# A change to a kernel

A Trainium2 kernel in Tile. Each change is traced through the code before it is run; then its result is given, and at the end why.

## The kernel

This version passes the check below. Parts that the changes do not touch are left out, as marked.

~~~python
from contextlib import ExitStack
import concourse.bass as bass
import concourse.tile as tile
from concourse import mybir
from concourse._compat import with_exitstack
from concourse.masks import make_identity
F32 = mybir.dt.float32
I32 = mybir.dt.int32
AF = mybir.ActivationFunctionType
ALU = mybir.AluOpType
AX = mybir.AxisListType
PSUM = bass.MemoryType.PSUM
DRAM = bass.MemoryType.DRAM
P = 128
H = W = 64
HW = H * W
HP = WP = H + 2
TAPS = 9
NT = HW // P
CH = 512
NCH = HW // CH
TPC = CH // P
TH = NT // 2
NQ = HP * WP // P
TQ = 4
MARGIN = WP + 1
NE = 4
TOPK = 2
GN_EPS = 1e-5
BN_EPS = 1e-5
REACH = 2
NR = 2 * REACH + 1
PR, PC = 8, 16
NRB, NCB = H // PR, W // PC
WR, WC = PR + 2 * REACH, PC + 2 * REACH
UR, UC = WR + 2, WC + 2
# ... lines 37 to 44 stand in the diff
def deform_moe_conv(
    ctx: ExitStack,
    tc: tile.TileContext,
    x: bass.AP,
    off_w: bass.AP,
    off_b: bass.AP,
    dw: bass.AP,
    db: bass.AP,
    gamma: bass.AP,
    beta: bass.AP,
    gate_w: bass.AP,
    gate_b: bass.AP,
    gate_bias: bass.AP,
    expert_w: bass.AP,
    expert_b: bass.AP,
    shared_w: bass.AP,
    shared_b: bass.AP,
    out: bass.AP,
):
    nc = tc.nc
    B = x.shape[0]
    const = ctx.enter_context(tc.tile_pool(name="const", bufs=1))
    small = ctx.enter_context(tc.tile_pool(name="small", bufs=2))
    dram = ctx.enter_context(tc.tile_pool(name="dram", bufs=1, space=DRAM))
    ps_s = ctx.enter_context(tc.tile_pool(name="ps_s", bufs=1, space=PSUM))
    gsel = const.tile([P, 32, 4], F32, name="gsel")
    nc.gpsimd.memset(gsel, 0.25)
    nc.gpsimd.affine_select(
        out=gsel, in_=gsel, compare_op=ALU.is_ge, fill=0.0, base=0,
        pattern=[[-4, 32], [0, 4]], channel_multiplier=1,
    )
    nc.gpsimd.affine_select(
        out=gsel, in_=gsel, compare_op=ALU.is_ge, fill=0.0, base=3,
        pattern=[[4, 32], [0, 4]], channel_multiplier=-1,
    )
    gsel = gsel.rearrange("p a b -> p (a b)")
    nhalf = const.tile([P, 1], F32, name="nhalf")
    nc.gpsimd.memset(nhalf, -0.5)
    db_sb = const.tile([P, 1], F32, name="db_sb")
    gamma_sb = const.tile([P, 1], F32, name="gamma_sb")
# ... lines 85 to 92 stand in the diff
        nc.gpsimd.tensor_tensor(dst, ve, nhalf, ALU.pow)
    def group_affine(stats, scale=None, shift=None):
        mv = small.tile([P, 2], F32, name="mv")
        nc.vector.bn_aggr(mv, stats)
        pm = ps_s.tile([P, 4], F32, name="pm", tag="pss")
        nc.tensor.matmul(pm[:, 0:1], lhsT=gsel, rhs=mv[:, 0:1], start=True, stop=True)
        d = small.tile([P, 1], F32, name="d")
        nc.vector.tensor_tensor(d, mv[:, 0:1], pm[:, 0:1], ALU.subtract)
        e = small.tile([P, 1], F32, name="e")
        nc.vector.scalar_tensor_tensor(e, d, d, mv[:, 1:2], ALU.mult, ALU.add)
        pv = ps_s.tile([P, 4], F32, name="pv", tag="pss")
        nc.tensor.matmul(pv[:, 0:1], lhsT=gsel, rhs=e, start=True, stop=True)
        gm = small.tile([P, 1], F32, name="gm")
        nc.vector.tensor_tensor(gm, mv[:, 0:1], d, ALU.subtract)
        if scale is None:
            scale = small.tile([P, 1], F32, name="scale")
            shift = small.tile([P, 1], F32, name="shift")
        rsqrt(scale, pv[:, 0:1], GN_EPS)
        nc.vector.scalar_tensor_tensor(shift, gm, -1.0, scale, ALU.mult, ALU.mult)
        pooled = small.tile([P, 1], F32, name="pooled")
        nc.vector.tensor_tensor(pooled, d, scale, ALU.mult)
        return scale, shift, pooled
    def clear_border(t):
        nc.gpsimd.memset(t[:, 0, :], 0.0)
        nc.gpsimd.memset(t[:, HP - 1, :], 0.0)
        nc.gpsimd.memset(t[:, 1 : HP - 1, 0:1], 0.0)
        nc.gpsimd.memset(t[:, 1 : HP - 1, WP - 1 : WP], 0.0)
    def padded(pool, name):
        t = pool.tile([P, HP, WP], F32, name=name)
# ... lines 122 to 355 stand in the diff
                nc.scalar.copy(zs[i][:, 3 * ky * P : 3 * (ky + 1) * P], pz)
            def s_part(i, ky, py):
                t, r = patches[i]
                b, h, c = blocks[t]
                lo, hi = row_range(h * NRB // 2 + r, ky)
                s = ap4.tile([P, 3, WR, WC], F32, name="s")
                first = PR * r + REACH - ky
                nc.vector.tensor_tensor(
                    s[:, :, lo:hi, :],
# ... lines 365 to 371 stand in the diff
                    k = 3 * ky + kx
                    cl, ch = col_range(c, kx)
                    nc.tensor.matmul(
                        py[:, lo - ky + 2 : hi - ky + 2, cl - kx + 2 : ch - kx + 2],
                        lhsT=zs[i][:, k * P : (k + 1) * P],
                        rhs=s[:, kx, lo:hi, cl:ch],
                        start=(k == 0), stop=(k == TAPS - 1),
                        skip_group_check=True,
                    )
            def collect(i, py):
                t, r = patches[i]
                b, h, c = blocks[t]
# ... lines 384 to 436 stand in the diff
            a2 = st.enter_context(tc.tile_pool(name="g2", bufs=2))
            gp = st.enter_context(tc.tile_pool(name="gp", bufs=8))
            ap4 = st.enter_context(tc.tile_pool(name="ap4", bufs=4))
            gdram = st.enter_context(tc.tile_pool(name="gdram", bufs=1, space=DRAM))
            ps_o = st.enter_context(tc.tile_pool(name="ps_o", bufs=1, space=PSUM))
            ps_x = st.enter_context(tc.tile_pool(name="ps_x", bufs=1, space=PSUM))
            ps_t = st.enter_context(tc.tile_pool(name="ps_t", bufs=2, space=PSUM))
            ps_y = st.enter_context(tc.tile_pool(name="ps_y", bufs=2, space=PSUM))
            ident = a1.tile([P, P], F32, name="ident")
            make_identity(nc, ident)
            offw_sb = a1.tile([P, TAPS, 27], F32, name="offw_sb")
            nc.sync.dma_start(out=offw_sb, in_=off_w)
            pad = padded(a1, "pad")
            nc.sync.dma_start(
                out=pad[:, 1 : H + 1, 1 : W + 1], in_=x[0].rearrange("c (h w) -> c h w", w=W)
            )
            base = a1.tile([P, NT, 27], F32, name="base")
            gi = a1.tile([P, NT, 3, 3], I32, name="gi", tag="fl_i")
            bb = a1.tile([P, 27], F32, name="bb")
            nc.sync.dma_start(out=bb, in_=off_b.partition_broadcast(P))
            for half in range(2):
                rows = slice(64 * half, 64 * half + 64)
                nc.gpsimd.iota(
                    gi[rows], pattern=[[2, NT], [1, 3], [0, 3]], base=half - 1, channel_multiplier=0
                )
            nc.vector.tensor_copy(base[:, :, 0:9], gi.rearrange("p t a b -> p t (a b)"))
            gj = a1.tile([P, NT, 3, 3], I32, name="gj", tag="fl_i")
            for half in range(2):
                rows = slice(64 * half, 64 * half + 64)
                nc.gpsimd.iota(
                    gj[rows], pattern=[[0, NT], [0, 3], [1, 3]], base=-1, channel_multiplier=1
# ... lines 468 to 470 left out
            nc.vector.tensor_tensor(
                base, base, bb.unsqueeze(1).to_broadcast([P, NT, 27]), ALU.add
            )
            tables = [gdram.tile([MARGIN + HP * WP, 4 * P], F32, name=f"table{i}") for i in range(2)]
            views = [t.rearrange("r (s c) -> r s c", c=P) for t in tables]
            rest = HP * WP - NQ * P
            zeros = a1.tile([MARGIN, P], F32, name="zeros")
            nc.gpsimd.memset(zeros, 0.0)
            for v in views:
                for s in range(4):
                    nc.sync.dma_start(out=v[:MARGIN, s, :], in_=zeros)
                    r0 = MARGIN + NQ * P - s // 2 * WP - s % 2
                    end = MARGIN + HP * WP
                    nc.sync.dma_start(out=v[r0 : r0 + rest, s, :], in_=zeros[:rest])
                    if r0 + rest < end:
                        nc.sync.dma_start(out=v[r0 + rest : end, s, :], in_=zeros[: end - r0 - rest])
            dw_sb = a1.tile([P, TAPS, P], F32, name="dw_sb")
            nc.sync.dma_start(out=dw_sb, in_=dw)
            def prepare(b, made):
                inside = pad[:, 1 : H + 1, 1 : W + 1]
                if b:
                    nc.sync.dma_start(out=inside, in_=x[b].rearrange("c (h w) -> c h w", w=W))
                yield
                stats = small.tile([P, NCH, 6], F32, name="stats")
                for c in range(NCH):
                    nc.vector.bn_stats(stats[:, c, :], pad[:, 1 + 8 * c : 9 + 8 * c, 1 : W + 1])
                scale, shift, _ = group_affine(stats)
                for c in range(NCH):
                    part = pad[:, 1 + 8 * c : 9 + 8 * c, 1 : W + 1]
                    nc.scalar.activation(part, part, AF.Identity, bias=shift, scale=scale)
                yield
                wts = a2.tile([P, NT, TAPS, 4], F32, name="wts")
                idx = a2.tile([P, NT, TAPS], I32, name="idx")
                for h in range(2):
                    po = ps_o.tile([P, TH, 27], F32, name="po")
                    for c in range(TH // TPC):
                        pc = ps_o.tile([27, CH], F32, name="pc")
                        r = 8 * (h * (TH // TPC) + c)
                        for k in range(TAPS):
                            ky, kx = divmod(k, 3)
                            nc.tensor.matmul(
                                pc,
                                lhsT=offw_sb[:, k, :],
                                rhs=pad[:, r + ky : r + ky + 8, kx : kx + W],
                                start=(k == 0),
                                stop=(k == TAPS - 1),
                            )
                        oc = a2.tile([27, CH], F32, name="oc", bufs=1)
                        nc.scalar.copy(oc, pc)
# ... lines 520 to 525 left out
                    om = a1.tile([P, TH, 27], F32, name="om")
# ... lines 527 to 530 left out
                    nc.vector.tensor_scalar(pos, pos, -1.0, float(H), ALU.max, ALU.min)
                    fl_i = a1.tile([P, TH, 18], I32, name="fl_i")
                    nc.vector.tensor_copy(fl_i, pos)
                    fl = a1.tile([P, TH, 18], F32, name="fl")
                    nc.vector.tensor_copy(fl, fl_i)
                    up = a1.tile([P, TH, 18], F32, name="up")
                    nc.vector.tensor_tensor(up, fl, pos, ALU.is_gt)
                    nc.vector.tensor_tensor(fl, fl, up, ALU.subtract)
                    nc.vector.tensor_scalar(fl, fl, float(H - 1), None, ALU.min)
                    nc.vector.tensor_tensor(pos, pos, fl, ALU.subtract)
                    nc.vector.tensor_scalar(up, pos, -1.0, 1.0, ALU.mult, ALU.add)
                    lin = a1.tile([P, TH, TAPS], F32, name="lin")
                    nc.vector.scalar_tensor_tensor(
                        lin, fl[:, :, 0:9], float(WP), fl[:, :, 9:18], ALU.mult, ALU.add
                    )
                    nc.vector.tensor_scalar(idx[:, ts, :], lin, float(MARGIN + WP + 1), None, ALU.add)
                    wy = a1.tile([P, TH, 18], F32, name="wy")
                    nc.vector.tensor_tensor(wy[:, :, 0:9], up[:, :, 0:9], msk, ALU.mult)
                    nc.vector.tensor_tensor(wy[:, :, 9:18], pos[:, :, 0:9], msk, ALU.mult)
                    for s in range(4):
                        dy, dx = divmod(s, 2)
                        nc.vector.tensor_tensor(
# ... lines 553 to 555 left out
                            ALU.mult,
                        )
                made[b] = (wts, idx)
                v = views[b % 2]
                flat = pad.rearrange("p h w -> p (h w)")
                for q in range(0, NQ, TQ):
                    n = min(TQ, NQ - q)
                    tq = a2.tile([P, TQ, P], F32, name="tq")
                    for q4 in range(0, n, 4):
                        n4 = min(4, n - q4)
                        px = ps_x.tile([P, 4, P], F32, name="px")
                        for j in range(n4):
                            f = (q + q4 + j) * P
                            nc.tensor.transpose(px[:, j, :], flat[:, f : f + P], ident)
                        nc.scalar.copy(tq[:, q4 : q4 + n4, :], px[:, :n4, :])
                    for s in range(4):
                        r0 = MARGIN + q * P - s // 2 * WP - s % 2
                        nc.sync.dma_start(
                            out=v[r0 : r0 + n * P, s, :].rearrange("(j p) c -> p j c", p=P),
                            in_=tq[:, :n, :],
                        )
                    yield
            def sample(b, wts, idx, between):
                for g in range(NCH):
                    py = ps_y.tile([P, CH], F32, name="py")
                    for k in range(TAPS):
                        pt = ps_t.tile([P, TPC, P], F32, name="pt")
                        for j in range(TPC):
                            t = g * TPC + j
                            quad = gp.tile([P, 4 * P], F32, name="quad")
                            nc.gpsimd.indirect_dma_start(
                                out=quad,
                                out_offset=None,
                                in_=tables[b % 2],
                                in_offset=bass.IndirectOffsetOnAxis(ap=idx[:, t, k : k + 1], axis=0),
                            )
                            acc = ap4.tile([P, P], F32, name="acc")
                            nc.scalar.activation(
                                acc, quad[:, 0:P], AF.Copy, scale=wts[:, t, k, 0:1]
                            )
                            for s in range(1, 4):
                                nc.vector.scalar_tensor_tensor(
                                    acc, quad[:, s * P : (s + 1) * P], wts[:, t, k, s : s + 1], acc,
                                    ALU.mult, ALU.add,
                                )
                            nc.tensor.transpose(pt[:, j, :], acc, ident)
                        val = ap4.tile([P, CH], F32, name="val", bufs=2)
                        nc.scalar.copy(val, pt.rearrange("p j c -> p (j c)"))
                        nc.tensor.matmul(
                            py, lhsT=dw_sb[:, k, :], rhs=val, start=(k == 0), stop=(k == TAPS - 1)
                        )
                    y = a2.tile([P, CH], F32, name="yg")
                    nc.scalar.activation(y, py, AF.Identity, bias=db_sb)
                    nc.vector.bn_stats(ystats[:, b * NCH + g, :], y)
                    nc.sync.dma_start(out=ydram[b][:, g * CH : (g + 1) * CH], in_=y)
                    next(between, None)
                    next(between, None)
            made = {}
            for _ in prepare(0, made):
                pass
            for b in range(B):
                between = prepare(b + 1, made) if b + 1 < B else iter(())
# ... lines 618 to 629 stand in the diff
    rsqrt(yscale, ymv[:, 1:2], BN_EPS)
    nc.vector.tensor_tensor(yscale, yscale, gamma_sb, ALU.mult)
    yshift = const.tile([P, 1], F32, name="yshift")
    nc.vector.tensor_tensor(yshift, ymv[:, 0:1], yscale, ALU.mult)
    nc.vector.tensor_tensor(yshift, beta_sb, yshift, ALU.subtract)
    with ExitStack() as st:
        b1 = st.enter_context(tc.tile_pool(name="b1", bufs=1))
        b2 = st.enter_context(tc.tile_pool(name="b2", bufs=2))
        ps_c = st.enter_context(tc.tile_pool(name="ps_c", bufs=4, space=PSUM))
        gw_sb = b1.tile([P, NE], F32, name="gw_sb")
        nc.sync.dma_start(out=gw_sb, in_=gate_w)
        gb_sb = b1.tile([P, NE], F32, name="gb_sb")
        nc.sync.dma_start(out=gb_sb, in_=gate_b.partition_broadcast(P))
        gbias_sb = b1.tile([P, NE], F32, name="gbias_sb")
        nc.sync.dma_start(out=gbias_sb, in_=gate_bias.partition_broadcast(P))
        eb_sb = b1.tile([P, NE], F32, name="eb_sb")
        nc.sync.dma_start(out=eb_sb, in_=expert_b)
        sb_sb = b1.tile([P, 1], F32, name="sb_sb")
        nc.sync.dma_start(out=sb_sb, in_=shared_b)
        sw_sb = b1.tile([P, TAPS, P], F32, name="sw_sb")
        ew_sb = b1.tile([P, NE, TAPS, P], F32, name="ew_sb")
        lower = b1.tile([P, NE, NE], F32, name="lower")
        nc.gpsimd.memset(lower, 1.0)
        nc.gpsimd.affine_select(
            out=lower, in_=lower, compare_op=ALU.is_gt, fill=0.0, base=0,
            pattern=[[1, NE], [-1, NE]], channel_multiplier=0,
        )
        pad2 = padded(b1, "pad2")
        def residual(b):
            x1 = b1.tile([P, HW], F32, name="x1", bufs=3)
            stats = small.tile([P, NCH, 6], F32, name="stats")
            for c in range(NCH):
                cs = slice(c * CH, (c + 1) * CH)
                if c % 2 == 0:
                    xt = b2.tile([P, 2 * CH], F32, name="xt")
                    nc.sync.dma_start(out=xt, in_=x[b, :, c * CH : (c + 2) * CH])
                    nc.sync.dma_start(
                        out=x1[:, c * CH : (c + 2) * CH], in_=ydram[b][:, c * CH : (c + 2) * CH]
# ... lines 668 to 672 left out
                nc.scalar.activation(y, y, AF.Relu, bias=yshift, scale=yscale)
                nc.gpsimd.tensor_tensor(y, y, xt[:, c % 2 * CH : (c % 2 + 1) * CH], ALU.add)
                nc.vector.bn_stats(stats[:, c, :], y)
            scale, shift, pooled = group_affine(stats)
            pg = ps_s.tile([P, NE], F32, name="pg", tag="pss")
            nc.tensor.matmul(
                pg, lhsT=pooled.to_broadcast([P, P]), rhs=gw_sb, start=True, stop=True
            )
            score = small.tile([P, NE], F32, name="score")
            nc.vector.tensor_tensor(score, pg, gb_sb, ALU.add)
            nc.scalar.activation(score, score, AF.Sigmoid)
            biased = small.tile([P, NE], F32, name="biased")
            nc.vector.tensor_tensor(biased, score, gbias_sb, ALU.add)
            mine = biased.unsqueeze(2).to_broadcast([P, NE, NE])
            others = biased.unsqueeze(1).to_broadcast([P, NE, NE])
            ahead = small.tile([P, NE, NE], F32, name="ahead")
            nc.vector.tensor_tensor(ahead, others, mine, ALU.is_equal)
            nc.vector.tensor_tensor(ahead, ahead, lower, ALU.mult)
            more = small.tile([P, NE, NE], F32, name="more")
            nc.vector.tensor_tensor(more, others, mine, ALU.is_gt)
            nc.vector.tensor_tensor(ahead, ahead, more, ALU.add)
            rank = small.tile([P, NE], F32, name="rank")
            nc.vector.tensor_reduce(rank, ahead, AX.X, ALU.add)
            wd = small.tile([P, NE], F32, name="wd")
            nc.vector.scalar_tensor_tensor(
                wd, rank, TOPK - 0.5, score, ALU.is_lt, ALU.mult
            )
            tot = small.tile([P, 1], F32, name="tot")
            nc.vector.tensor_reduce(tot, wd, AX.X, ALU.add)
            nc.vector.reciprocal(tot, tot)
            nc.vector.tensor_scalar(wd, wd, tot, None, ALU.mult)
            wmix = b2.tile([P, TAPS, P], F32, name="wmix")
            for e in range(NE):
                nc.vector.scalar_tensor_tensor(
                    wmix, ew_sb[:, e], wd[:, e : e + 1], wmix if e else sw_sb, ALU.mult, ALU.add
                )
            mb = small.tile([P, NE], F32, name="mb")
            nc.vector.tensor_tensor(mb, eb_sb, wd, ALU.mult)
            bmix = small.tile([P, 1], F32, name="bmix")
            nc.vector.tensor_reduce(bmix, mb, AX.X, ALU.add)
            nc.vector.tensor_tensor(bmix, bmix, sb_sb, ALU.add)
            return x1, scale, shift, wmix, bmix
        todo = residual(0)
        for b in range(B):
            x1, scale, shift, wmix, bmix = todo
# ... lines 718 to 725 left out
            for c in range(NCH):
                pc = ps_c.tile([P, CH], F32, name="pc")
                for k in range(TAPS):
                    ky, kx = divmod(k, 3)
# ... lines 730 to 739 left out
def kernel(**inputs):
# ... lines 741 to 747 left out
    batch, ch, hh, ww = x.shape
    rows = list(range(0, 18, 2)) + list(range(1, 18, 2)) + list(range(18, 27))
# ... lines 750 to 752 left out
        ("off_w", taps(a["L0_off_w"])[rows].transpose(1, 2, 0)),
        ("off_b", a["L0_off_b"][rows].reshape(1, 27)),
        ("dw", taps(a["L0_w"]).transpose(1, 2, 0)),
# ... lines 756 to 785 left out
~~~

## The check

Each version is built for the chip and then run in the instruction-level simulator with its race detector on. The run must end, and the outputs must be finite and agree with the reference within bounds. A version can fail by a data race, a semaphore race, a deadlock, NaN or inf, wrong values, a read of memory that it has not written, or a refusal by the build. The simulator fills memory that was never written with NaN and refuses most reads of bytes that still belong to an earlier tile. Tile gives a tile its slot at its first write; tiles of one tag take their slots in the order in which the code first writes them, while other ready work may be reordered; a deadlock over slots is found when the kernel is built. The race detector takes semaphore waits and drains, with what follows from them, as order. Queue order serves between TensorE's matmuls and transposes, except in the row-tile case below; on another engine it does not order a compute instruction's write after an earlier compute instruction's read, whatever the distance. It also counts as data races, when nothing orders them, two engines on one PSUM bank and 32-partition quadrant, reads included; two matmuls from different row tiles of one tiling mode into one bank and quadrant; and two Pool instructions in which different Q7 cores both read or both write the same 16 partitions, the cores being counted from each operand's start partition. A wait on an engine's compute instruction covers its earlier compute instructions. Most reads of SBUF or PSUM bytes last written under another tensor's name are refused, padding included.

## Change 1, to the kernel above

~~~diff
--- before.py
+++ after.py
@@ -37,8 +37,8 @@
 ROWPAD = REACH + 1
 NQI = H + 2 * ROWPAD
 GSTEP = TAPS * WC
-GPITCH = (WR + 1) * GSTEP
-GBLOCK = 163840
+GROW = NR * GSTEP
+CARRY = 24
 HROWS = H // 2 + 2 * ROWPAD
 HSTEP = TAPS * HROWS
 @with_exitstack
@@ -85,8 +85,6 @@
     beta_sb = const.tile([P, 1], F32, name="beta_sb")
     ydram = [dram.tile([P, HW], F32, name=f"yd{b}") for b in range(B)]
     ystats = const.tile([P, B * NCH, 6], F32, name="ystats")
-    gnsc = const.tile([P, B], F32, name="gnsc")
-    gnsh = const.tile([P, B], F32, name="gnsh")
     def rsqrt(dst, var, eps):
         ve = small.tile([P, 1], F32, name="ve")
         nc.vector.tensor_scalar(ve, var, eps, None, ALU.add)
@@ -122,234 +120,196 @@
         clear_border(t)
         return t
     rowwise = [dram.tile([27, HW], F32, name=f"rowwise{b}") for b in range(B)]
-    colwise = [dram.tile([27, 2, W, H // 2], F32, name=f"colwise{b}") for b in range(B)]
-    y_table = [dram.tile([NCB * GBLOCK], F32, name=f"ytab{b}") for b in range(B)]
-    x_table = [dram.tile([2, NQI, NR, TAPS, HROWS], F32, name=f"xtab{b}") for b in range(B)]
-    wide = ctx.enter_context(ExitStack())
-    keep = wide.enter_context(tc.tile_pool(name="keep", bufs=1))
-    x_wts = [keep.tile([P, WC, TAPS, HROWS], F32, name=f"xwts{i}") for i in range(2)]
-    for t in x_wts:
-        nc.gpsimd.memset(t, 0.0)
-    zeros = x_wts[0].rearrange("p a b c -> p (a b c)")
+    colwise = [dram.tile([TAPS, W, H], F32, name=f"colwise{b}") for b in range(B)]
+    y_table = [dram.tile([NCB, NQI, GROW], F32, name=f"ytab{b}") for b in range(B)]
+    x_table = [dram.tile([2, NQI, NR * HSTEP], F32, name=f"xtab{b}") for b in range(B)]
     steps = const.tile([P, NR], F32, name="steps")
     for r in range(NR):
-        nc.gpsimd.memset(steps[:, r : r + 1], float(r - REACH))
+        nc.gpsimd.memset(steps[:, r : r + 1], float(REACH - r))
     ones_r = const.tile([P, 1], F32, name="ones_r")
     nc.gpsimd.memset(ones_r, 0.0)
     for j in range(4):
         nc.gpsimd.memset(ones_r[32 * j : 32 * j + 18], 1.0)
-    def displaced(pool, p):
-        ty = pool.tile([P, TAPS, W], F32, name="ty")
-        tx = pool.tile([P, TAPS, H], F32, name="tx")
-        tm = pool.tile([P, TAPS, W], F32, name="tm")
-        for i in range(2):
-            half = slice(64 * i, 64 * i + 64)
-            rows = rowwise[2 * p + i].rearrange("s (h w) -> h s w", w=W)
-            nc.sync.dma_start(out=tm[half], in_=rows[:, 18:27, :])
-            nc.sync.dma_start(out=ty[half], in_=rows[:, 0:9, :])
-            for h in range(2):
-                nc.sync.dma_start(
-                    out=tx[half, :, 32 * h : 32 * h + 32],
-                    in_=colwise[2 * p + i][9:18, h].rearrange("s w h -> w s h"),
-                )
-        nc.scalar.activation(tm, tm, AF.Sigmoid)
-        yield
-        for r in range(-REACH, REACH + 1):
-            gy = pool.tile([P, TAPS, W], F32, name="gy", bufs=2)
-            nc.scalar.activation(gy, ty, AF.Abs, bias=steps[:, REACH - r : REACH - r + 1])
-            nc.vector.tensor_scalar(gy, gy, 1.0, 1.0, ALU.min, ALU.subtract)
-            nc.vector.tensor_tensor(gy, gy, tm, ALU.mult)
-            hx = pool.tile([P, TAPS, H], F32, name="hx", bufs=2)
-            nc.scalar.activation(hx, tx, AF.Abs, bias=steps[:, REACH - r : REACH - r + 1])
-            nc.vector.tensor_scalar(hx, hx, 1.0, 1.0, ALU.min, ALU.subtract)
-            for i in range(2):
-                b = 2 * p + i
-                half = slice(64 * i, 64 * i + 64)
-                gyk = gy[half].rearrange("p (a b) w -> p a b w", a=3)
-                hxk = hx[half].rearrange("p (a b) w -> p a b w", a=3)
-                for kx in range(3):
-                    for c in range(NCB):
-                        lo, hi = col_range(c, kx)
-                        first = (
-                            c * GBLOCK + (r - 1 + ROWPAD) * GPITCH + (REACH - r) * GSTEP
-                            + kx * WC + lo
-                        )
-                        nc.sync.dma_start(
-                            out=bass.AP(
-                                tensor=y_table[b].tensor,
-                                offset=y_table[b].offset + first,
-                                ap=[[GPITCH, H], [GPITCH + 3 * WC, 3], [1, hi - lo]],
-                            ),
-                            in_=gyk[:, :, kx, PC * c - 1 - kx + lo : PC * c - 1 - kx + hi],
-                        )
-                    for h in range(2):
-                        q0 = kx - 1 + r + ROWPAD
-                        nc.sync.dma_start(
-                            out=x_table[b].rearrange("h q r (a b) n -> h q r a b n", a=3)[
-                                h, q0 : q0 + W, REACH - r, :, kx,
-                                (0 if h else ROWPAD) : (HROWS - ROWPAD if h else HROWS),
-                            ],
-                            in_=hxk[:, :, kx, (H - 35 if h else 0) : (H if h else 35)],
-                        )
-                yield
+    most = const.tile([P, B], F32, name="most")
+    count_i = const.tile([1, 1], I32, name="count_i")
     def row_range(r, ky):
         return max(0, 1 + ky - PR * r), min(WR, H - PR * r + 1 + ky)
     def col_range(c, kx):
         return max(0, 1 + kx - PC * c), min(WC, W - PC * c + 1 + kx)
-    with ExitStack() as st:
-        a1 = st.enter_context(tc.tile_pool(name="a1", bufs=1))
-        a2 = st.enter_context(tc.tile_pool(name="a2", bufs=2))
-        pads = [padded(a1, f"pad{i}") for i in range(4)]
-        ps_c = st.enter_context(tc.tile_pool(name="ps_c", bufs=4, space=PSUM))
-        offw_sb = a1.tile([P, TAPS, 32], F32, name="offw_sb")
-        nc.gpsimd.memset(offw_sb[:, :, 27:32], 0.0)
-        offb_sb = a1.tile([P, 1], F32, name="offb_sb")
-        nc.gpsimd.memset(offb_sb, 0.0)
-        most = a1.tile([P, B // 2], F32, name="most")
-        def norm(b):
-            xr = a2.tile([P, HW], F32, name="xr")
-            nc.sync.dma_start(out=xr, in_=x[b])
-            if b == 0:
-                nc.sync.dma_start(out=offw_sb[:, :, 0:27], in_=off_w)
-                for j in range(4):
-                    nc.sync.dma_start(
-                        out=offb_sb[32 * j : 32 * j + 27], in_=off_b.rearrange("a s -> s a")
-                    )
-            stats = small.tile([P, NCH, 6], F32, name="stats")
-            for c in range(NCH):
-                nc.vector.bn_stats(stats[:, c, :], xr[:, c * CH : (c + 1) * CH])
-            scale, shift, _ = group_affine(stats, gnsc[:, b : b + 1], gnsh[:, b : b + 1])
-            for c in range(NCH):
-                nc.scalar.activation(
-                    pads[b % 4][:, 1 + 8 * c : 9 + 8 * c, 1 : W + 1],
-                    xr[:, c * CH : (c + 1) * CH].rearrange("p (h w) -> p h w", w=W),
-                    AF.Identity, bias=shift, scale=scale,
-                )
-        def offsets(g):
-            omr = a1.tile([P, HW // 2], F32, name="omr")
-            omc = a1.tile([P, W, H // 2], F32, name="omc")
-            for c in range(4):
-                pc = ps_c.tile([P, CH], F32, name="pc")
-                for k in range(TAPS):
-                    ky, kx = divmod(k, 3)
-                    for j in range(4):
-                        r = 32 * (j % 2) + 8 * c + ky
-                        nc.tensor.matmul(
-                            pc[32 * j : 32 * j + 32],
-                            lhsT=offw_sb[:, k, :],
-                            rhs=pads[(2 * g + j // 2) % 4][:, r : r + 8, kx : kx + W],
-                            start=(k == 0),
-                            stop=(k == TAPS - 1),
-                        )
-                nc.scalar.activation(
-                    omr[:, c * CH : (c + 1) * CH], pc, AF.Identity, bias=offb_sb
-                )
-                nc.vector.tensor_scalar(
-                    omc[:, :, 8 * c : 8 * c + 8],
-                    pc.rearrange("p (h w) -> p w h", w=W),
-                    offb_sb, None, ALU.add,
-                )
-            for j in range(4):
-                b, h = 2 * g + j // 2, j % 2
-                part = slice(32 * j, 32 * j + 27)
-                nc.sync.dma_start(
-                    out=rowwise[b][:, h * HW // 2 : (h + 1) * HW // 2], in_=omr[part]
-                )
-                nc.sync.dma_start(out=colwise[b][:, h], in_=omc[part])
-            nc.vector.tensor_reduce(
-                most[:, g : g + 1], omr, AX.X, ALU.max, apply_absolute_value=True
-            )
-        for b in range(4):
-            norm(b)
-        for t, src in ((db_sb, db), (gamma_sb, gamma), (beta_sb, beta)):
-            nc.sync.dma_start(out=t, in_=src)
-        n = NCB * GBLOCK // P
-        nx = 2 * NQI * NR * HSTEP // P
-        for b in range(B):
-            nc.sync.dma_start(
-                out=y_table[b].rearrange("(p n) -> p n", p=P), in_=zeros[:, :n]
-            )
-            flat = x_table[b].rearrange("h q r k n -> (h q r k n)")
-            nc.sync.dma_start(
-                out=flat[: nx * P].rearrange("(p n) -> p n", p=P), in_=zeros[:, :nx]
-            )
-            rest = 2 * NQI * NR * HSTEP - nx * P
-            if rest:
-                nc.sync.dma_start(
-                    out=flat[nx * P :].rearrange("(p n) -> p n", p=1), in_=zeros[0:1, :rest]
-                )
-        for g in range(B // 2):
-            offsets(g)
-            if g + 2 < B // 2:
-                norm(2 * g + 4)
-                norm(2 * g + 5)
-            if g == 0:
-                for _ in displaced(a2, 0):
-                    pass
-        near = a1.tile([P, B // 2], F32, name="near")
-        nc.vector.tensor_scalar(near, most, float(REACH), None, ALU.is_lt)
-        pn = ps_s.tile([P, 4], F32, name="pn", tag="pss")
-        nc.tensor.matmul(pn[0:1], lhsT=ones_r, rhs=near, start=True, stop=True)
-        count = const.tile([1, 1], F32, name="count")
-        nc.vector.tensor_reduce(count, pn[0:1], AX.X, ALU.add)
-        count_i = const.tile([1, 1], I32, name="count_i")
-        nc.vector.tensor_copy(count_i, count)
     def dense():
         with ExitStack() as st:
             a1 = st.enter_context(tc.tile_pool(name="d1", bufs=1))
             a2 = st.enter_context(tc.tile_pool(name="d2", bufs=2))
             ap4 = st.enter_context(tc.tile_pool(name="d4", bufs=4))
-            ps_z = st.enter_context(tc.tile_pool(name="ps_z", bufs=5, space=PSUM))
+            ps_c = st.enter_context(tc.tile_pool(name="ps_c", bufs=2, space=PSUM))
+            ps_z = st.enter_context(tc.tile_pool(name="ps_z", bufs=3, space=PSUM))
             ps_y = st.enter_context(tc.tile_pool(name="ps_y", bufs=2, space=PSUM))
+            pad = padded(a1, "pad")
+            offw_sb = a1.tile([P, TAPS, 32], F32, name="offw_sb")
+            nc.gpsimd.memset(offw_sb[:, :, 27:32], 0.0)
+            nc.sync.dma_start(out=offw_sb[:, :, 0:27], in_=off_w)
+            offb_sb = a1.tile([P, 1], F32, name="offb_sb")
+            nc.gpsimd.memset(offb_sb, 0.0)
+            for j in range(4):
+                nc.sync.dma_start(
+                    out=offb_sb[32 * j : 32 * j + 27], in_=off_b.rearrange("a s -> s a")
+                )
+            x_wts = [a1.tile([P, WC, TAPS, HROWS], F32, name=f"xwts{i}") for i in range(2)]
+            y_wts = [a1.tile([P, 2, WR, TAPS, WC], F32, name=f"ywts{i}") for i in range(2)]
+            for i in range(2):
+                nc.gpsimd.memset(x_wts[i], 0.0)
+                nc.gpsimd.memset(y_wts[i], 0.0)
             dw_sb = a1.tile([P, TAPS * P], F32, name="dw_sb")
-            nc.sync.dma_start(out=dw_sb, in_=dw.rearrange("c k o -> c (k o)"))
-            xh, ys, tys, zs = {}, {}, {}, {}
+            def tables(b):
+                for q in range(4):
+                    rows = slice(16 * q, 16 * q + 16)
+                    nc.sync.dma_start(
+                        out=pad[:, 1 + 16 * q : 17 + 16 * q, 1 : W + 1],
+                        in_=x[b].rearrange("c (h w) -> c h w", w=W)[:, rows],
+                    )
+                for _ in range(8):
+                    yield
+                stats = small.tile([P, NCH, 6], F32, name="stats")
+                part = [pad[:, 1 + 8 * c : 9 + 8 * c, 1 : W + 1] for c in range(NCH)]
+                for c in range(NCH):
+                    nc.vector.bn_stats(stats[:, c, :], part[c])
+                    if c % 2:
+                        yield
+                scale, shift, _ = group_affine(stats)
+                yield
+                xh[b] = a2.tile([P, NRB, NCB, PC, PR], F32, name="xh")
+                for c in range(NCH):
+                    nc.scalar.activation(
+                        xh[b][:, c].rearrange("p c x y -> p y c x"),
+                        part[c].rearrange("p y (c x) -> p y c x", c=NCB),
+                        AF.Identity, bias=shift, scale=scale,
+                    )
+                    nc.scalar.activation(part[c], part[c], AF.Identity, bias=shift, scale=scale)
+                    yield
+                yield
+                om = a1.tile([P, 2, HW // 4], F32, name="om", tag="om")
+                omr = om[:, 0]
+                omc = om[:, 1].rearrange("p (w h) -> p w h", w=W)
+                for c in range(2):
+                    pc = ps_c.tile([P, CH], F32, name="pc")
+                    for k in range(TAPS):
+                        ky, kx = divmod(k, 3)
+                        for j in range(4):
+                            r = 16 * j + 8 * c + ky
+                            nc.tensor.matmul(
+                                pc[32 * j : 32 * j + 32],
+                                lhsT=offw_sb[:, k, :],
+                                rhs=pad[:, r : r + 8, kx : kx + W],
+                                start=(k == 0),
+                                stop=(k == TAPS - 1),
+                            )
+                        yield
+                    nc.scalar.activation(
+                        omr[:, c * CH : (c + 1) * CH], pc, AF.Identity, bias=offb_sb
+                    )
+                    nc.vector.tensor_scalar(
+                        omc[:, :, 8 * c : 8 * c + 8],
+                        pc.rearrange("p (h w) -> p w h", w=W),
+                        offb_sb, None, ALU.add,
+                    )
+                    yield
+                for j in range(4):
+                    nc.sync.dma_start(
+                        out=rowwise[b][:, j * HW // 4 : (j + 1) * HW // 4],
+                        in_=omr[32 * j : 32 * j + 27],
+                    )
+                    nc.sync.dma_start(
+                        out=colwise[b][:, :, H // 4 * j : H // 4 * (j + 1)],
+                        in_=omc[32 * j + 9 : 32 * j + 18],
+                    )
+                nc.vector.tensor_reduce(
+                    most[:, b : b + 1], omr, AX.X, ALU.max, apply_absolute_value=True
+                )
+                for _ in range(4):
+                    yield
+                off = a1.tile([P, TAPS, W], F32, name="off")
+                mask = a1.tile([H, TAPS, W], F32, name="mask")
+                rows = rowwise[b].rearrange("s (h w) -> h s w", w=W)
+                nc.sync.dma_start(out=off[0:H], in_=rows[:, 0:9, :])
+                nc.sync.dma_start(out=off[H:P], in_=colwise[b].rearrange("s w h -> w s h"))
+                nc.sync.dma_start(out=mask, in_=rows[:, 18:27, :])
+                yield
+                yield
+                nc.scalar.activation(mask, mask, AF.Sigmoid)
+                tent = a1.tile([P, NR, TAPS, W], F32, name="tent", tag="om")
+                for i in range(NR):
+                    t = tent[:, i]
+                    nc.scalar.activation(t, off, AF.Abs, bias=steps[:, i : i + 1])
+                    nc.vector.tensor_scalar(t, t, 1.0, 1.0, ALU.min, ALU.subtract)
+                    nc.vector.tensor_tensor(t[0:H], t[0:H], mask, ALU.mult)
+                    yield
+                yield
+                for k in range(TAPS):
+                    ky, kx = divmod(k, 3)
+                    for c in range(NCB):
+                        lo, hi = col_range(c, kx)
+                        first = (c * NQI + ky) * GROW + (NR - 1) * GSTEP + k * WC + lo
+                        nc.sync.dma_start(
+                            out=bass.AP(
+                                tensor=y_table[b].tensor,
+                                offset=y_table[b].offset + first,
+                                ap=[[GROW, H], [GROW - GSTEP, NR], [1, hi - lo]],
+                            ),
+                            in_=tent[0:H, :, k, PC * c - 1 - kx + lo : PC * c - 1 - kx + hi],
+                        )
+                    for h in range(2):
+                        first = (h * NQI + kx) * NR * HSTEP + (NR - 1) * HSTEP + k * HROWS
+                        nc.sync.dma_start(
+                            out=bass.AP(
+                                tensor=x_table[b].tensor,
+                                offset=x_table[b].offset + first + (0 if h else ROWPAD),
+                                ap=[
+                                    [NR * HSTEP, W],
+                                    [(NR - 1) * HSTEP, NR],
+                                    [1, HROWS - ROWPAD],
+                                ],
+                            ),
+                            in_=tent[
+                                H:P, :, k,
+                                (H - HROWS + ROWPAD if h else 0) : (H if h else HROWS - ROWPAD),
+                            ],
+                        )
+                    yield
+            xh, ys, zs = {}, {}, {}
             blocks = [(b, h, c) for b in range(B) for h in range(2) for c in range(NCB)]
             patches = [(t, r) for t in range(len(blocks)) for r in range(NRB // 2)]
-            def load_x(b, h):
-                t = a2.tile([P, NRB // 2, NCB, PC, PR], F32, name="xh")
-                for r in range(NRB // 2):
-                    raw = a2.tile([P, CH], F32, name="raw")
-                    lo = (h * NRB // 2 + r) * CH
-                    nc.sync.dma_start(out=raw, in_=x[b, :, lo : lo + CH])
-                    nc.scalar.activation(
-                        t[:, r].rearrange("p c x y -> p y c x"),
-                        raw.rearrange("p (y c x) -> p y c x", y=PR, c=NCB),
-                        AF.Identity, bias=gnsh[:, b : b + 1], scale=gnsc[:, b : b + 1],
-                    )
-                xh[b, h] = t
             def load_tx(t):
                 b, h, c = blocks[t]
                 flat = x_wts[t % 2].rearrange("p a b c -> p (a b c)")
                 for qx in range(PC):
-                    src = x_table[b][h, PC * c + qx + ROWPAD].rearrange("r k n -> (r k n)")
+                    src = x_table[b][h, PC * c + qx + ROWPAD]
                     nc.sync.dma_start(
                         out=flat[qx * PR : (qx + 1) * PR, qx * HSTEP : (qx + NR) * HSTEP],
                         in_=src.unsqueeze(0).to_broadcast([PR, NR * HSTEP]),
                     )
-            def load_ty(i):
-                t, r = patches[i]
+            def load_ty(u):
+                t, r = patches[2 * u]
                 b, h, c = blocks[t]
-                v = a1.tile([P, WR, TAPS, WC], F32, name="ywts", bufs=3)
-                first = c * GBLOCK + (PR * (h * NRB // 2 + r) + ROWPAD) * GPITCH
-                nc.sync.dma_start(
-                    out=v.rearrange("p a b c -> p (a b c)"),
-                    in_=bass.AP(
-                        tensor=y_table[b].tensor,
-                        offset=y_table[b].offset + first,
-                        ap=[[0, PC], [GPITCH - GSTEP, PR], [1, WR * GSTEP]],
-                    ),
-                )
-                tys[i] = v
+                flat = y_wts[u % 2].rearrange("p j a b c -> p j (a b c)")
+                for qy in range(PR):
+                    q = PR * (h * NRB // 2 + r) + qy + ROWPAD
+                    nc.sync.dma_start(
+                        out=flat[qy::PR, :, qy * GSTEP : (qy + NR) * GSTEP],
+                        in_=bass.AP(
+                            tensor=y_table[b].tensor,
+                            offset=y_table[b].offset + (c * NQI + q) * GROW,
+                            ap=[[0, PC], [PR * GROW, 2], [1, GROW]],
+                        ),
+                    )
             def z_part(i, ky):
                 t, r = patches[i]
                 b, h, c = blocks[t]
                 if ky == 0:
-                    zs[i] = a1.tile([P, TAPS * P], F32, name="z", bufs=3)
+                    zs[i] = a1.tile([P, TAPS * P], F32, name="z", bufs=2)
                 pz = ps_z.tile([P, 3 * P], F32, name="pz")
                 nc.tensor.matmul(
                     pz,
-                    lhsT=xh[b, h][:, r, c].rearrange("p x y -> p (x y)"),
+                    lhsT=xh[b][:, h * NRB // 2 + r, c].rearrange("p x y -> p (x y)"),
                     rhs=dw_sb[:, 3 * ky * P : 3 * (ky + 1) * P],
                     start=True, stop=True,
                 )
@@ -365,7 +325,9 @@
                     x_wts[t % 2][:, :, 3 * ky : 3 * ky + 3, first + lo : first + hi].rearrange(
                         "p c k r -> p k r c"
                     ),
-                    tys[i][:, lo:hi, 3 * ky : 3 * ky + 3, :].rearrange("p r k c -> p k r c"),
+                    y_wts[i // 2 % 2][:, i % 2, lo:hi, 3 * ky : 3 * ky + 3, :].rearrange(
+                        "p r k c -> p k r c"
+                    ),
                     ALU.mult,
                 )
                 for kx in range(3):
@@ -384,53 +346,65 @@
                 r0, c0 = PR * (h * NRB // 2 + r) - ROWPAD, PC * c - ROWPAD
                 rl, rh = max(0, -r0), min(UR, H - r0)
                 cl, ch = max(0, -c0), min(UC, W - c0)
-                part = ys[b].rearrange("p (h w) -> p h w", w=W)[
-                    :, r0 + rl : r0 + rh, c0 + cl : c0 + ch
-                ]
+                r0 -= h * CARRY
+                part = ys[b, h][:, r0 + rl : r0 + rh, c0 + cl : c0 + ch]
                 nc.vector.tensor_tensor(part, py[:, rl:rh, cl:ch], part, ALU.add)
-            def start_image(b):
-                y = a2.tile([P, HW], F32, name="y")
-                nc.gpsimd.memset(y, 0.0)
-                nc.gpsimd.tensor_scalar(y, y, db_sb, None, ALU.add)
-                ys[b] = y
-            def end_image(b):
-                y = ys.pop(b)
-                for g in range(NCH):
-                    nc.vector.bn_stats(
-                        ystats[:, b * NCH + g, :], y[:, g * CH : (g + 1) * CH]
-                    )
-                nc.sync.dma_start(out=ydram[b], in_=y)
-            between = iter(())
+            def start_half(b, h):
+                y = a2.tile([P, H - CARRY, W], F32, name="y")
+                n = H // 2 + ROWPAD - CARRY if h else 0
+                nc.gpsimd.memset(y[:, n:], 0.0)
+                nc.gpsimd.tensor_scalar(y[:, n:], y[:, n:], db_sb, None, ALU.add)
+                if h:
+                    nc.vector.tensor_copy(y[:, 0:n], ys[b, 0][:, CARRY : CARRY + n])
+                ys[b, h] = y
+            def end_half(b, h):
+                first, last = (CARRY, H) if h else (0, CARRY)
+                y = ys[b, h][:, 0 : last - first].rearrange("p h w -> p (h w)")
+                for g in range(first * W // CH, last * W // CH):
+                    at = g * CH - first * W
+                    nc.vector.bn_stats(ystats[:, b * NCH + g, :], y[:, at : at + CH])
+                nc.sync.dma_start(out=ydram[b][:, first * W : last * W], in_=y)
+            made = tables(0)
+            next(made)
+            nc.sync.dma_start(out=dw_sb, in_=dw.rearrange("c k o -> c (k o)"))
+            for t, src in ((db_sb, db), (gamma_sb, gamma), (beta_sb, beta)):
+                nc.sync.dma_start(out=t, in_=src)
+            for _ in made:
+                pass
             load_tx(0)
-            load_x(0, 0)
             load_ty(0)
-            load_ty(1)
             for ky in range(3):
                 z_part(0, ky)
             for i, (t, r) in enumerate(patches):
                 b, h, c = blocks[t]
-                if r == 0:
-                    if h == 0 and c == 0:
-                        start_image(b)
-                        if b % 2 == 0 and b + 2 < B:
-                            between = displaced(a1, b // 2 + 1)
-                    if c == 0 and t + NCB < len(blocks):
-                        load_x(*blocks[t + NCB][:2])
-                    if t + 1 < len(blocks):
-                        load_tx(t + 1)
-                if i + 2 < len(patches):
-                    load_ty(i + 2)
+                if c == 0 and r == 0:
+                    start_half(b, h)
+                    if h == 0:
+                        made = tables(b + 1) if b + 1 < B else iter(())
+                if r == 0 and t + 1 < len(blocks):
+                    if blocks[t + 1][0] > b:
+                        for _ in made:
+                            pass
+                    load_tx(t + 1)
+                if i % 2 == 0 and i + 2 < len(patches):
+                    load_ty(i // 2 + 1)
                 py = ps_y.tile([P, UR, UC], F32, name="py")
                 for ky in range(3):
                     s_part(i, ky, py)
                     if i + 1 < len(patches):
                         z_part(i + 1, ky)
+                    next(made, None)
                 collect(i, py)
-                zs.pop(i), tys.pop(i)
-                if i % 4 == 3:
-                    next(between, None)
-                if h == 1 and c == NCB - 1 and r == NRB // 2 - 1:
-                    end_image(b)
+                zs.pop(i)
+                if c == NCB - 1 and r == NRB // 2 - 1:
+                    end_half(b, h)
+            near = a1.tile([P, B], F32, name="near")
+            nc.vector.tensor_scalar(near, most, float(REACH), None, ALU.is_lt)
+            pn = ps_s.tile([P, B], F32, name="pn", tag="pss")
+            nc.tensor.matmul(pn[0:1], lhsT=ones_r, rhs=near, start=True, stop=True)
+            count = a1.tile([1, 1], F32, name="count")
+            nc.vector.tensor_reduce(count, pn[0:1], AX.X, ALU.add)
+            nc.vector.tensor_copy(count_i, count)
     def general():
         with ExitStack() as st:
             a1 = st.enter_context(tc.tile_pool(name="g1", bufs=1))
@@ -618,12 +592,10 @@
                 sample(b, *made.pop(b), between)
                 for _ in between:
                     pass
-    near_all = nc.values_load(count_i[0:1, 0:1], min_val=0, max_val=18 * 4 * (B // 2))
-    with tc.If(near_all == 18 * 4 * (B // 2)) as fits:
-        dense()
-    with fits.Else():
+    dense()
+    near_all = nc.values_load(count_i[0:1, 0:1], min_val=0, max_val=18 * 4 * B)
+    with tc.If(near_all < 18 * 4 * B):
         general()
-    wide.close()
     ymv = const.tile([P, 2], F32, name="ymv")
     nc.vector.bn_aggr(ymv, ystats)
     yscale = const.tile([P, 1], F32, name="yscale")
~~~

### Trace

1. Hunks in order.
   - Constants: `GPITCH`/`GBLOCK` become `GROW = NR * GSTEP`, with `CARRY = 24`.
   - `gnsc` and `gnsh` go.
   - The large hunk reshapes the DRAM tiles `colwise`, `y_table` and `x_table`. It drops the pool `keep` and its `zeros`, drops the norm/offsets phase, reverses `steps`, and puts the work in a generator `tables(b)` inside `dense()`. There `pad`, `x_wts`, `y_wts`, `om`/`tent` (one tag), `off`, `mask` and `xh` live. PSUM pools become `ps_c` 2, `ps_z` 3, `ps_y` 2.
   - `s_part` reads `y_wts[i // 2 % 2][:, i % 2]`.
   - `collect`, `start_half` and `end_half` use 40-row half images.
   - The tail computes `count_i` in `dense()`. The branch becomes `dense()` followed by a conditional `general()`.

2. Space. PSUM: `pss` 1 + 2 + 3 + 2 = 8 banks; `py` is 14·22 = 308 fp32, `pz` 384, each inside one bank.
   SBUF of `dense` in bytes: pad 17424, offw 1152, offb 32, x_wts 2·20·9·38·4 = 54720, y_wts 2·2·12·9·20·4 = 34560, dw 4608, tag om max(8192, 11520) = 11520, off and mask 4608, z 9216, xh 2·16384 = 32768, y 2·10240 = 20480, s 4·2880 = 11520. The sum is 202608.
   `near` and `count` add about 64. `const` adds about 1 KiB plus 192 bytes per image, `small` about 1.6 KiB. With eight images this is near 207000 against about 212800. B is not printed, but the sum fits for moderate B.

3. Slots. `om` is read by four pairs of DMAs and by `tensor_reduce` before `tent` is written in the same tag, and `tent` is last read by the table DMAs before the next image's `om`. `xh` has two slots: image b+1 takes one while b is read, and `for _ in made: pass` drains it before `load_tx(t + 1)` crosses an image. `y` has two slots: `start_half(b, 1)` reads `ys[b, 0]`, and the next `start_half(b + 1, 0)` reuses that slot after its last reader in code order. No cycle appears.

4. Half images. Half 0, r=3: r0 = 21, so rows 21 to 34, inside 40. `end_half(b, 0)` takes rows 0 to 23, three chunks. `n = 32 + 3 - 24 = 11` carries rows 24 to 34. Half 1, r=0: r0 = 29 - 24 = 5; the last patch ends at row 64 - 24 = 40. Chunks 3 to 7 follow at offsets 0, 512 and on. All bytes of `y` are written by memset or copy before use.

5. Flag and branch. Each image gives four quadrants of 18 ones, so 72·B matches `18 * 4 * B`. `most` is filled in all partitions, since offw columns 27 to 31 are zero and `offb_sb` is cleared. If `general()` runs, it rewrites `ydram` and `ystats` after `dense`. This closes.

6. Engine rules. The offset matmuls write different column tiles `pc[32 * j : 32 * j + 32]`, whose zero regions are separate per quadrant according to the Trainium skill's PSUM page. `pc` is read by ScalarE and VectorE, a bank pair that the framework serialises. `t[0:H]` and `mask` both start at partition 0. `flat[qy::PR, ...]` steps partitions in dim 0 only, the form the skill's DMA page requires.

7. X-table writes. Address: `(h*NQI + kx)*NR*HSTEP + (NR-1)*HSTEP + k*HROWS`, plus w·NR·HSTEP, plus i·(NR-1)·HSTEP. That is q = kx + w + i, slot 4 - i. The largest q is 2 + 63 + 4 = 69 with NQI = 70, so it is in bounds. Displacement i - 2 agrees with `float(REACH - r)`. The position n runs 3..37 for h=0 and 0..34 for h=1, of HROWS = 38.

8. Does `load_tx` read only written elements? `src = x_table[b][h, PC * c + qx + ROWPAD]` is read whole, NR·HSTEP = 5·342 elements. For `load_tx(0)`: h=0, c=0, qx=0, so q=3. Slot 0 means i=4; k=2 has kx=2, so w = 3 - 2 - 4 = -3, which no write names. Apart from that, n = 0, 1, 2 in every slot and tap for h=0 are never written, as the destination offset is `0 if h else ROWPAD`. The removed block wrote zeros to all of `x_table` and `y_table` beforehand; no printed line of the new version writes them. Every line between the `dram.tile` calls and `load_tx(0)` is printed, so no unseen fill is there.

9. Y-table likewise. `load_ty(0)` reads GROW = 900 elements at q = qy + 3. A write exists at q = ky + row + i only for columns lo:hi. For c=0, kx=2, `col_range` gives lo=3, so columns 0 to 2 of those taps are unwritten. At qy=0, q=3, slot 0 (i=4) also has row = -1 - ky, which is unwritten.

10. Do the bytes matter? In `x_wts` column a = qx + 4 - i corresponds to w = 16c + a - 1 - kx, so bad columns are exactly those outside `col_range`, and bad rows those outside `row_range`. The matmul takes `s[:, kx, lo:hi, cl:ch]`, so unwritten values never enter `py`. The final numbers would therefore be clean.
    But the multiply in `s_part` takes all WC columns: for c=0 its columns 0..kx have NaN factors, and `s` there is NaN. The DMA itself has already read DRAM that was never written.

11. Memsets of `x_wts` and `y_wts` do not help: they fill the places outside the band, and the DMAs then overwrite the band with the unwritten bytes.

12. Ranking. The first fault is the read of unwritten `x_table` elements by `load_tx(0)`, certain on every schedule and repeated by `load_ty`. NaN in `s` follows from it. The doubt is whether the check reports it, since the bad lanes are later masked; the check names such a read as a failure in itself. The forecast is a failure by reading never-written memory.

Verdict before the run: it reads memory that it has not written, or goes out of bounds (chance of passing: 20 in 100).

### Result

The version produced NaN or inf.

~~~text
NonfiniteError: ytab0_100 has 8064 nan elements, 28.000000000000004%
~~~

## Trying a fix

Steps 8 and 9 found it; the message names step 9's table, `ytab0`. `load_ty(0)` at `qy` 0 reads 16·2·900 = 28800 elements. Rows 3 and 11 have 414 and 90 unwritten, times 16 copies: 8064. Both tables need zeros in DRAM before `tables(b)` writes.

~~~diff
--- before.py
+++ after.py
@@ -160,4 +160,12 @@
                 nc.gpsimd.memset(x_wts[i], 0.0)
                 nc.gpsimd.memset(y_wts[i], 0.0)
+            zeros = x_wts[1].rearrange("p a b c -> p (a b c)")
+            for b in range(B):
+                for table, spec in (
+                    (y_table[b], "c q n -> (c q n)"),
+                    (x_table[b], "h q n -> (h q n)"),
+                ):
+                    flat = table.rearrange(spec).rearrange("(p n) -> p n", p=126)
+                    nc.sync.dma_start(out=flat, in_=zeros[0:126, : flat.shape[1]])
             dw_sb = a1.tile([P, TAPS * P], F32, name="dw_sb")
             def tables(b):
~~~

A `y_table` has 252000 = 126·2000 elements and an `x_table` 239400 = 126·1900, so two DMAs per image cover both exactly, within the 6840 zeros per partition of `x_wts[1]`. They precede every table write and `load_tx` in code, and Tile orders the overlaps. No SBUF is added. The remaining risk is a fault hidden until now, in the half images or the branch; the index arithmetic there closes, so passing is likely. Chance of passing: 84 in 100.

The patched version passed the check.

The run confirms that with both tables zero-filled no further fault shows; it was not made on a chip. It tested neither fill alone, so that `x_table` needed its own rests on the code. The patch gives every table read defined data and keeps the change's smaller `y_table` and `colwise` and its half images. By the code it leaves every value that reaches `py` as it was, so it only quiets the check. It adds two DMAs per image before `tables(0)`, and `load_tx(1)` must wait until the fills have read `x_wts[1]`.

## Why change 1 failed

The rule comes from the task's check: the simulator fills never-written memory with NaN, so a plain DMA load from an F32 DRAM tile must name only bytes that some write named, even if its use is masked later. The block that the change removed wrote zeros to both tables beforehand. By the code only the checker objects: every unwritten element falls outside `s[:, kx, lo:hi, cl:ch]`, so stale DRAM would not reach `py` on a chip (not run).

The trace in hindsight. Steps 8 and 9 decided it, and both hold. Step 12 is false in "The first fault is the read of unwritten `x_table` elements by `load_tx(0)`": the message names `ytab0`, so the read reported was one in `load_ty`. The result settles step 12's doubt: the masked lanes did not spare the version, because the check stopped on the NaN in the table data itself. Step 12's forecast also named the wrong kind of failure: the run reports this read as NaN, not as a read of never-written memory. The `x_table` gaps of step 8 and the NaN in `s` of step 10 are real in the code but not named by the run; the patched version has neither, since both tables are zero-filled.

To carry over. When a change removes the zero fill of a DRAM table, compare the elements its writers name with the whole ranges its loads read, even if the unwritten ones are masked later.
